# Cross-attention, routed low-rank branch, grouped-query attention and dequantised gated feed-forward block

A Trainium2 kernel in raw Bass, and a series of changes to it. Each change is traced through the code, then its result is given.

The sync queue streams weight and context chunks of 512 columns: the first eight into their own slots, the rest through the four-slot ring `raw`, each refill held by `lo_done`. ScalarE makes the high part of every chunk (`hi`, counted by `s_hi`). GpSimd (`lo`, counted by `s_lo`) and, for the context, VectorE (`ctx_lo`, counted by `s_loc`) make the low parts, and TensorE sums three products per pair. Layer normalisation passes each token tile through `headT` or `score` (in the last of its four passes, through `raw`): VectorE writes it (`s_xn`), TensorE transposes it (`s_xt`), ScalarE and VectorE split the result (`s_xhi`, `s_xlo`). Cross-attention, a routed low-rank branch, 64 grouped-query steps and 14 feed-forward units follow, each stage adding into `resid`. Engines are ordered only by explicit semaphore counts.

## The inputs

The reference program's inputs, by name, type and shape:

~~~text
x: float32 [8, 128, 512]
ctx_4096: float32 [8, 128, 512]
mask_1x1xSxS2_ff0: float32 [1, 1, 128, 128]
L0_xattn_Wq: float32 [512, 512]
L0_xattn_bq: float32 [512]
L0_xattn_Wk: float32 [512, 512]
L0_xattn_bk: float32 [512]
L0_ffn_W: float32 [512, 512]
L0_ffn_b: float32 [512]
L0_ffn_A: float32 [64, 512]
L0_ffn_B: float32 [512, 64]
L0_ffn_gate_w: float32 [4, 512]
L0_ffn_gate_b: float32 [4]
L1_xattn_q_proj_w: float32 [4096, 512]
L1_xattn_k_proj_w: float32 [1024, 512]
L1_xattn_v_proj_w: float32 [1024, 512]
L1_xattn_o_proj_w: float32 [512, 4096]
L1_xattn_q_norm_w: float32 [128]
L1_xattn_k_norm_w: float32 [128]
L1_ffn_gate_w: int32 [512, 1792]
L1_ffn_gate_z: int32 [4, 1792]
L1_ffn_gate_s: float32 [4, 1792]
L1_ffn_up_w: int32 [512, 1792]
L1_ffn_up_z: int32 [4, 1792]
L1_ffn_up_s: float32 [4, 1792]
L1_ffn_down_w: int32 [1792, 512]
L1_ffn_down_z: int32 [14, 512]
L1_ffn_down_s: float32 [14, 512]
~~~

## The kernel

This version passes the check below. Parts that the changes do not touch are left out, as marked.

~~~python
from contextlib import ExitStack
import concourse.bass as bass
from concourse import mybir
F32 = mybir.dt.float32
F32R = mybir.dt.float32r
I32 = mybir.dt.int32
ALU = mybir.AluOpType
ACT = mybir.ActivationFunctionType
AX_X = mybir.AxisListType.X
P = 128
T = 8
HALF = T // 2
D = 512
KT = D // P
TOK = T * P
NKV = 8
REP = 4
RANKS = (8, 16, 32, 64)
RMAX = RANKS[-1]
NR = len(RANKS)
F = 1792
UNITS = F // P
EPS = 1e-5
SCALE0 = 1.0 / float(D) ** 0.5
SCALE1 = 1.0 / float(P) ** 0.5
RING = 4
FIRST = 8
WQ0, WKEY, WFFN, WVAL = 12, 16, 24, 28
WGRP = 36
STEPS = NKV * T
DONE = T + STEPS
BODY = 2 * T
def cross_attention_ffn(nc, x, ctx, ctxT, wk0, wq0, bqk, wkey, wffn, wval, agT, bTb, gate_b, norm_w, mask,
                        wqo, ffn_w, ffn_z, up_s, gd_s, out):
    with ExitStack() as stack:
        def sb(name, shape, dt=F32):
            return stack.enter_context(nc.sbuf_tensor(name, shape, dt))
        def sem(name):
            return stack.enter_context(nc.semaphore(name))
# ... lines 40 to 80 left out
        QUART = KT * TOK
# ... lines 82 to 93 left out
        UW = 3 * D
        GATE, UP, DOWN = (slice(k * D, (k + 1) * D) for k in range(3))
        def unit_raw(par, which):
            a = par * (2 * UW + D) + which * UW
            return kv[:, a:a + (D if which == 2 else UW)]
        accT = kv[:, 2 * QUART:3 * QUART].rearrange("p (c n) -> p c n", c=KT)
        def unit_w(par, part):
            return split[:, par, part * D:(part + 1) * D]
        def unit_h(par, part):
            a = (2 * par + part) * TOK
            return split[:, 2:4, :].rearrange("p b n -> p (b n)")[:, a:a + TOK]
        def wbuf(b, part):
            return split[:, b, part * KT * D:(part + 1) * KT * D].rearrange("p (m n) -> p m n", m=KT)
        ctxT_hi = split[:, 2, :].rearrange("p (m n) -> p m n", m=KT)
        ctxT_lo = split[:, 3, :].rearrange("p (m n) -> p m n", m=KT)
        KQ_BANK = (0, 1, 2, 3, 6, 7)
        WQ_BUF, WO_BUF = (1, 2), (0, 3)
# ... lines 111 to 126 left out
        def chunk_raw(c):
            if c < FIRST:
                return kv[:, 3 * QUART + c * D:3 * QUART + (c + 1) * D]
            return raw[:, c % RING, :]
        def as32(ap):
            return ap.bitcast(F32)
        def heads(ap):
            return ap.rearrange("p (h n) -> p h n", h=REP)
        def over(col, n):
            return col.unsqueeze(2).to_broadcast([P, col.shape[1], n])
        def tile(t):
            return slice(t * P, (t + 1) * P)
        def ln_buf(k, t):
            return raw[:, t % RING, :] if k == 3 else (headT, score)[t % 2][:]
        def ln_bank(k, t):
            return bank[(4, 5, 0, 1, 4, 5, 7, 0)[t] if k == 3 else 4 + t % 2]
        LN_GROUPS = ((0, HALF), (HALF, T - 1), (T - 1, T))
        bank = [stack.enter_context(nc.psum_tensor(f"bank{i}", [P, D], F32)) for i in range(8)]
# ... lines 145 to 171 left out
        s_pe0 = sem("probs0_copied")
        s_pv0 = sem("pv0")
        s_at0 = sem("attended0")
        s_ka = sem("key_product")
# ... lines 176 to 235 left out
        def lo_done(eng, c):
            if isinstance(c, int) and c < WQ0 and c % 3:
                eng.wait_ge(s_loc, c - c // 3)
            elif isinstance(c, int) and c < WQ0:
                eng.wait_ge(s_lo, c // 3 + 1)
            else:
                eng.wait_ge(s_lo, c - WQ0 + KT + 1)
        def at(p, k):
            return k if p is None else BODY * p + k
        def unit_at(p, k):
            return k if p is None else 2 * p + k
        gate1 = (headT, sq)
        @block.sync
        def _(sp):
            def load(c, src):
                if c >= FIRST + RING:
                    lo_done(sp, c - RING)
                sp.dma_start(chunk_raw(c), src).then_inc(s_first[c] if c < FIRST else s_raw[c % RING], 16)
            for k in range(KT):
                load(3 * k, wk0[k])
                for h in range(2):
                    load(3 * k + 1 + h, ctxT[k, :, h * D:(h + 1) * D])
                if k in (1, 2):
                    half = slice(HALF * (k - 1), HALF * k)
                    sp.dma_start(resid[:, half, :], x[half].rearrange("b p d -> p b d")).then_inc(s_x[k - 1], 16)
            for dst, src in ((bias, bqk), (nw, norm_w), (mask_sb, mask), (gb, gate_b.to_broadcast([P, NR])),
                             (gds, gd_s)):
                sp.dma_start(dst[:], src).then_inc(s_small, 16)
            for c in range(WQ0, WGRP):
                w, c0 = [(w, c0) for w, c0 in ((wq0, WQ0), (wkey, WKEY), (wffn, WFFN), (wval, WVAL))
                         if c >= c0][-1]
                load(c, w[c - c0])
                if c == WKEY - 1:
                    sp.dma_start(ctxn, ctx.rearrange("b p d -> p b d")).then_inc(s_ctxn, 16)
                if c == WFFN - 1:
                    sp.wait_ge(s_pv0, T)
                    sp.dma_start(ag_sb, agT).then_inc(s_lora, 16)
                    sp.dma_start(btb_sb, bTb).then_inc(s_lora, 16)
            for k in range(2 * KT):
                load(WGRP + k, wqo[k])
            def next_group_chunk(i, p):
                c = WGRP + T + i
                lo_done(sp, WGRP + T + at(p, i) - RING)
                sp.dma_start(raw[:, c % RING, :], wqo[T + i if p is None else BODY * p + (T + i)]).then_inc(s_raw[c % RING], 16)
            with sp.Fori(0, STEPS // BODY - 1) as p:
                for j in range(BODY):
                    next_group_chunk(j, p)
            for i in range(STEPS - BODY, STEPS - T):
                next_group_chunk(i, None)
            def load_unit(i, par):
                for which, src in ((0, ffn_w[i]), (1, ffn_z[bass.ds(i, 1), :].to_broadcast([P, UW])),
                                   (2, up_s[bass.ds(i, 1), :].to_broadcast([P, D]))):
                    dst = unit_raw(par, which)
                    sp.dma_start(dst if which == 2 else dst.bitcast(I32), src).then_inc(s_uw[par], 16)
            for par in range(2):
                sp.wait_ge(s_c, T * -(-(par + 1) * (2 * UW + D) // TOK))
                load_unit(par, par)
            with sp.Fori(0, UNITS // 2 - 1) as p:
                for u in range(2):
                    sp.wait_ge(s_ud, 2 * p + u + 1)
                    sp.wait_ge(s_ul, 2 * p + u + 1)
                    load_unit(2 * p + u + 2, u)
            for t in range(T):
                sp.wait_ge(s_add, DONE + t + 1)
                sp.dma_start(out[t], resid[:, t, :]).then_inc(s_out, 16)
            sp.wait_ge(s_out, 16 * T)
        @block.gpsimd
        def _(pool):
# ... lines 304 to 309 left out
            pool.wait_ge(s_const, 4)
            def lo(c, n=None):
                pool.wait_ge(s_hi, (c if n is None else n) + 1)
                pool.tensor_tensor(chunk_dst(c, 1), chunk_raw(c), as32(chunk_dst(c, 0)),
                                   ALU.subtract).then_inc(s_lo, 1)
            def ln_rstd(k, h):
                n = 2 * k + h
                first, end = LN_GROUPS[h] if k == 3 else (HALF * h, HALF * (h + 1))
                cols, size = slice(first, end), end - first
                pool.wait_ge(s_ag, T * k + end)
                pool.tensor_tensor(veps[:, cols], mv[:, cols, 1], eps[:, 0:size], ALU.add).then_inc(s_ve, 1)
                pool.wait_ge(s_ve, n + 1)
                pool.tensor_tensor(rstd[:, cols], veps[:, cols], mhalf[:, 0:size], ALU.pow).then_inc(s_rstd, 1)
            def rms_of(par, n, s_in, s_mid, s_done):
                pool.wait_ge(s_in, n)
                pool.tensor_tensor(msq[:, par, :], ssq[:, par, :], eps[:, 0:REP], ALU.add).then_inc(s_mid, 1)
                pool.wait_ge(s_mid, n)
                pool.tensor_tensor(rms[:, par, :], msq[:, par, :], mhalf[:, 0:REP], ALU.pow).then_inc(s_done, 1)
            for k in range(2):
                lo(3 * k)
            ln_rstd(0, 0)
            lo(3 * 2)
            ln_rstd(0, 1)
            lo(3 * 3)
            for c in range(WQ0, WFFN):
                lo(c)
            ln_rstd(1, 0)
            for m in range(2 * T):
                rms_of(m % 2, m + 1, s_ks, s_km, s_kr)
                if m == 1:
                    ln_rstd(1, 1)
                if T + 1 <= m < T + 1 + KT:
                    lo(WFFN + m - (T + 1))
            for c in range(WVAL, WVAL + 2 * KT):
                lo(c)
            for h in range(2):
                ln_rstd(2, h)
            for c in range(WGRP, WGRP + KT):
                lo(c)
            def up_scale(i, p):
                n, par = unit_at(p, i), i % 2
                pool.wait_ge(s_us, n + 1)
                pool.tensor_tensor(unit_raw(par, 0)[:, UP], unit_raw(par, 1)[:, UP], unit_raw(par, 2), ALU.mult)\
                    .then_inc(s_um, 1)
            def up_lo(i, p):
                n, par = unit_at(p, i), i % 2
                pool.wait_ge(s_uh, n + 1)
                pool.tensor_tensor(unit_w(par, 2), unit_raw(par, 0)[:, UP], as32(unit_w(par, 1)), ALU.subtract)\
                    .then_inc(s_ul, 1)
            def hidden_lo(i, p, h):
                n, par = unit_at(p, i), i % 2
                pool.wait_ge(s_hh, 2 * n + h + 1)
                pool.tensor_tensor(unit_h(par, 1)[:, h * D:(h + 1) * D], norm[:, h, :],
                                   as32(unit_h(par, 0)[:, h * D:(h + 1) * D]), ALU.subtract).then_inc(s_hl, 1)
            def gate_add(i, p, h):
                g = (score, prob)[h]
                pool.wait_ge(s_g0, 2 * (2 * unit_at(p, i) + h) + 2)
                pool.tensor_tensor(g[:], g[:], gate1[h][:], ALU.add).then_inc(s_ga, 1)
            def unit(i, p):
                more = p is not None or i < UNITS - 1
                gate_add(i, p, 0)
                if i >= 1:
                    hidden_lo(i - 1, p, 1)
                if more:
                    up_scale(i + 1, p)
                gate_add(i, p, 1)
                hidden_lo(i, p, 0)
                if more:
                    up_lo(i + 1, p)
            def step(j, p):
                if 0 <= j + 3 and (p is not None or j + 3 < STEPS):
                    i = j + 3
                    rms_of(0, at(p, i) + 1, s_sq, s_ms, s_rr)
                if 0 <= j + 2 and (p is not None or j + 2 < STEPS):
                    i = j + 2
                    pool.wait_ge(s_ri, at(p, i) + 1)
                    pool.tensor_tensor(heads(prob[:]), heads(prob[:]), over(rinv[:, 0:REP], P), ALU.mult)\
                        .then_inc(s_pn, 1)
                if j == -1:
                    for c in range(WGRP + KT, WGRP + 2 * KT):
                        lo(c)
                if j >= 0 and (p is not None or j < STEPS - T):
                    lo(WGRP + T + j, WGRP + T + at(p, j))
            for j in range(-3, 0):
                step(j, None)
# ... lines 395 to 397 left out
            for j in range(STEPS - BODY, STEPS):
# ... lines 399 to 401 left out
                if j == STEPS - 5:
                    up_lo(0, None)
                    up_scale(1, None)
                if j == STEPS - 3:
                    up_lo(1, None)
                if j == STEPS - 4:
                    ln_rstd(3, 0)
            ln_rstd(3, 1)
            ln_rstd(3, 2)
            for h in range(2):
                gate_add(0, None, h)
            hidden_lo(0, None, 0)
            unit(1, None)
            with pool.Fori(0, UNITS // 2 - 2) as p:
                for u in range(2):
                    unit(u + 2, p)
            for i in range(UNITS - 2, UNITS):
                unit(i, None)
            hidden_lo(UNITS - 1, None, 1)
        @block.scalar
        def _(act):
            def hi(c, p=None):
                turn = (c - FIRST) // RING if p is None else (c - FIRST) // RING + p * (BODY // RING)
                if c < FIRST:
                    act.wait_ge(s_first[c], 16)
                else:
                    act.wait_ge(s_raw[c % RING], 16 * (turn + 1))
                act.activation(chunk_dst(c, 0), chunk_raw(c), ACT.Copy).then_inc(s_hi, 1)
            def ln_hi(k, t, keep=False):
                n = T * k + t
                act.wait_ge(s_xt, n + 1)
                src = ln_bank(k, t)[:].rearrange("p (m n) -> p m n", m=KT)
                if keep:
                    act.activation(xnT32[:, :, tile(t)], src, ACT.Copy)
                act.activation(xnT_hi[:, :, tile(t)], src, ACT.Copy).then_inc(s_xhi, 1)
            for c in range(WKEY):
                hi(c)
            act.wait_ge(s_small, 80)
            for n in range(4 * KT):
                m, h = (n % (2 * KT)) // 2, n % 2
                is_q = n // (2 * KT)
                act.wait_ge(s_kq, n + 1)
                dst = (k0T, q0T)[is_q]
                act.activation(dst[:, m, h * D:(h + 1) * D], bank[KQ_BANK[n % 6]][:], ACT.Identity,
                               bias=bias[:, KT * (1 - is_q) + m:KT * (1 - is_q) + m + 1]).then_inc(s_kqe, 1)
                if n < T:
                    ln_hi(0, n)
                if 2 * KT <= n < 3 * KT:
                    hi(WKEY + n - 2 * KT)
            for c in range(WKEY + KT, WFFN):
                hi(c)
            p0 = norm[:].rearrange("p a n -> p (a n)")
            for b in range(T):
                act.wait_ge(s_nm0, b // HALF + 1)
                act.activation(p0[:, tile(b)], bank[4 + b // HALF][:, tile(b % HALF)], ACT.Exp,
                               bias=nmax[:, b:b + 1], scale=SCALE0, accum_out=rsum[:, b:b + 1]).then_inc(s_ex0, 1)
            for h in range(2):
                act.wait_ge(s_pt0, HALF * (h + 1))
                act.activation((headT, sq)[h][:], bank[6 + h][:], ACT.Copy).then_inc(s_pe0, 1)
            def squares(src, par, s_done):
                for h in range(REP):
                    done = act.activation(sq[:, tile(h)], src[:, tile(h)], ACT.Square, scale=float(P) ** -0.5,
                                          accum_out=ssq[:, par, h:h + 1])
                done.then_inc(s_done, 1)
            act.wait_ge(s_wqk, 1)
            act.wait_ge(s_pv0, T)
            for m in range(2 * T + 2):
                if m < 2 * T:
                    act.wait_ge(s_ka, m + 1)
                    if m >= 2:
                        act.wait_ge(s_kr, m - 1)
                    if m >= 1:
                        act.wait_ge(s_ks, m)
                    squares(bank[6 + m % 2], m % 2, s_ks)
                if 5 <= m < 5 + T:
                    ln_hi(1, m - 5, keep=True)
                if m >= 2:
                    n = m - 2
                    act.wait_ge(s_kt, n + 1)
                    g0 = REP * (n // T)
                    act.activation(keyT.rearrange("p (g n) -> p g n", g=NKV)[:, g0:g0 + REP, tile(n % T)],
                                   heads(bank[2 + n % 2][:]), ACT.Copy, scale=wqk[:, 0:1]).then_inc(s_ke, 1)
                if T + 1 <= m < T + 1 + KT:
                    hi(WFFN + m - (T + 1))
            for c in range(WVAL, WVAL + KT):
                if c == WVAL:
                    act.wait_ge(s_ka, 2 * T)
                hi(c)
            for h in range(2):
                act.wait_ge(s_ht, HALF * (h + 1))
                act.activation(hmT[0:RMAX, h * D:(h + 1) * D], bank[4 + h][0:RMAX, :], ACT.Copy).then_inc(s_he, 1)
            act.wait_ge(s_w, T)
            for c in range(WVAL + KT, WGRP):
                hi(c)
            def copy_values(m):
                act.wait_ge(s_v, m + 1)
                vb, t = divmod(m, T)
                act.activation(val[:, t * NKV * P + vb * D:t * NKV * P + (vb + 1) * D], bank[6 + m % 2][:],
                               ACT.Copy).then_inc(s_ve1, 1)
            for m in range(2 * T - 3):
                copy_values(m)
                if 4 <= m < 4 + T:
                    ln_hi(2, m - 4)
                if T <= m < T + KT:
                    hi(WGRP + m - T)
            def step(j, p):
                def valid(k):
                    return 0 <= k and (p is not None or k < STEPS)
                if valid(j + 1):
                    i = j + 1
# ... lines 512 to 525 left out
                if valid(j + 2):
# ... lines 527 to 529 left out
                    for h in range(REP):
                        done = act.activation(prob[:, tile(h)], score[:, tile(h)], ACT.Exp, bias=nmax[:, h:h + 1],
                                              accum_out=rsum[:, h:h + 1])
                    done.then_inc(s_ex, 1)
                if j == -1:
                    copy_values(2 * T - 1)
                    for c in range(WGRP + KT, WGRP + 2 * KT):
                        hi(c)
                if j >= 0 and (p is not None or j < STEPS - T):
                    if j % T == KT:
                        act.wait_ge(s_f, at(p, j - KT) + 1)
                    hi(WGRP + T + j, p)
                if valid(j + 1):
                    act.wait_ge(s_e, at(p, j + 1) + 1)
                    act.activation(aoT_hi[:], bank[6][:], ACT.Copy).then_inc(s_ah, 1)
            def up_hi(i, p):
                n, par = unit_at(p, i), i % 2
                act.wait_ge(s_um, n + 1)
                if i >= 2:
                    act.wait_ge(s_u, 2 * (n - 1))
                act.activation(unit_w(par, 1), unit_raw(par, 0)[:, UP], ACT.Copy).then_inc(s_uh, 1)
# ... lines 551 to 566 left out
            def gate_scale(i, p, h):
                n, par = unit_at(p, i), i % 2
                if h == 0:
                    act.wait_ge(s_gs, n + 1)
                for k in range(2):
                    act.wait_ge(s_gp, KT * (2 * n + h) + k + 1)
                    if i >= 1 and k == 0:
                        act.wait_ge(s_hm, 2 * (n - 1) + h + 1)
                    if i >= 1 and k == 1:
                        act.wait_ge(s_ga, 2 * (n - 1) + h + 1)
                    act.activation((score, prob)[h][:] if k == 0 else gate1[h][:], bank[k][:], ACT.Copy,
                                   scale=gate_s[:, par, k:k + 1]).then_inc(s_g0, 1)
            def silu(i, p, h):
                n = unit_at(p, i)
                act.wait_ge(s_gc, 2 * (2 * n + h + 1))
                act.activation((score, prob)[h][:], (score, prob)[h][:], ACT.Silu).then_inc(s_si, 1)
            def gate_scales(i, p):
                act.activation(gate_s[:, i % 2, :], gds[:, bass.ds(unit_at(p, i), 1), 0:KT], ACT.Copy)\
                    .then_inc(s_gs, 1)
            def down_scales(i, p):
                act.activation(down_s[:, i % 2, :], gds[:, bass.ds(unit_at(p, i), 1), KT:2 * KT], ACT.Copy)\
                    .then_inc(s_ds, 1)
            def hidden_hi(i, p, h):
                n, par = unit_at(p, i), i % 2
                act.wait_ge(s_hm, 2 * n + h + 1)
                if i >= 2:
                    act.wait_ge(s_dn, T * (n - 2) + HALF * (h + 1))
                act.activation(unit_h(par, 0)[:, h * D:(h + 1) * D], norm[:, h, :], ACT.Copy).then_inc(s_hh, 1)
# ... lines 595 to 607 left out
            for t in range(HALF):
                ln_hi(3, t)
            gate_scales(0, None)
            gate_scale(0, None, 0)
            for t in range(HALF, T):
                ln_hi(3, t)
            silu(0, None, 0)
            down_scales(0, None)
# ... lines 616 to 627 left out
        def _(dve):
            def ln_tile_stats(t):
                dve.bn_stats(st[:, t, :], resid[:, t, :]).then_inc(s_st, 1)
            def ln_stats(k, h, first=None, end=None, done=0):
                first, end = HALF * h if first is None else first, HALF * (h + 1) if end is None else end
                for t in range(first + done, end):
                    ln_tile_stats(t)
                for t in range(first, end):
                    dve.wait_ge(s_st, T * k + t + 1)
                    dve.bn_aggr(mv[:, t, :], st[:, t, :]).then_inc(s_ag, 1)
            def ln_norm(k, t):
                n = T * k + t
                group = [h for h, (first, _) in enumerate(LN_GROUPS) if t >= first][-1] if k == 3 else t // HALF
                dve.wait_ge(s_rstd, 2 * k + group + 1)
                ring = RING if k == 3 else 2
                if n >= ring and not (k == 3 and t < ring):
                    dve.wait_ge(s_xt, n - ring + 1)
                dve.tensor_scalar(ln_buf(k, t), resid[:, t, :], mv[:, t, 0:1], rstd[:, t:t + 1],
                                  ALU.subtract, ALU.mult).then_inc(s_xn, 1)
            def ln_lo(k, t):
                n = T * k + t
                dve.wait_ge(s_xhi, n + 1)
                dve.tensor_tensor(xnT_lo[:, :, tile(t)], ln_bank(k, t)[:].rearrange("p (m n) -> p m n", m=KT),
                                  as32(xnT_hi[:, :, tile(t)]), ALU.subtract).then_inc(s_xlo, 1)
            def ctx_lo(c):
                dve.wait_ge(s_hi, c + 1)
                dve.tensor_tensor(chunk_dst(c, 1), chunk_raw(c), as32(chunk_dst(c, 0)), ALU.subtract)\
                    .then_inc(s_loc, 1)
            for k in range(KT):
                for h in range(2):
                    ctx_lo(3 * k + 1 + h)
                if k in (1, 2):
                    dve.wait_ge(s_x[k - 1], 16)
                    ln_stats(0, k - 1)
            dve.wait_ge(s_small, 80)
            dve.tensor_tensor(wqk[:], nw[:, 0:1], nw[:, 1:2], ALU.mult).then_inc(s_wqk, 1)
            for t in range(T + 1):
                if t < T:
                    ln_norm(0, t)
                if t >= 1:
                    ln_lo(0, t - 1)
            for h in range(2):
                cols = slice(HALF * h, HALF * (h + 1))
                dve.wait_ge(s_sc0, HALF * (h + 1))
                dve.tensor_reduce(rinv[:, cols], heads(bank[4 + h][:]), AX_X, ALU.max).then_inc(s_mx0, 1)
                dve.wait_ge(s_mx0, h + 1)
                dve.tensor_scalar(nmax[:, cols], rinv[:, cols], -SCALE0, None, ALU.mult).then_inc(s_nm0, 1)
            dve.wait_ge(s_nm0, 2)
            for h in range(2):
                cols = slice(HALF * h, HALF * (h + 1))
                dve.wait_ge(s_ex0, HALF * (h + 1))
                dve.reciprocal(rinv[:, cols], rsum[:, cols]).then_inc(s_ri0, 1)
            for b in range(T):
                dve.wait_ge(s_ri0, b // HALF + 1)
                dve.wait_ge(s_pv0, b + 1)
                dve.scalar_tensor_tensor(out=resid[:, b, :], in0=bank[b % 4][:], scalar=rinv[:, b:b + 1],
                                         in1=resid[:, b, :], op0=ALU.mult, op1=ALU.add).then_inc(s_at0, 1)
                if b % HALF == HALF - 1:
                    dve.wait_ge(s_at0, b + 1)
                    ln_stats(1, b // HALF)
            dve.memset(hmT[RMAX:RMAX + 1, :], 1.0).then_inc(s_one, 1)
            for m in range(2 * T + 1):
                if 3 <= m < 3 + T:
                    ln_norm(1, m - 3)
                if m >= 1:
                    n = m - 1
# ... lines 694 to 698 left out
                if 5 <= m < 5 + T:
                    ln_lo(1, m - 5)
            for h in range(2):
                cols = slice(HALF * h, HALF * (h + 1))
                src = bank[6 + h][:, 0:HALF * (RMAX + NR)].rearrange("p (b n) -> p b n", b=HALF)
                dve.wait_ge(s_h, HALF * (h + 1))
                dve.tensor_copy(hs[:, cols, :], src[:, :, 0:RMAX])
                dve.tensor_tensor(sc[:, cols, :], src[:, :, RMAX:RMAX + NR],
                                  gb[:].unsqueeze(1).to_broadcast([P, HALF, NR]), ALU.add).then_inc(s_rt, 1)
            dve.wait_ge(s_rt, 2)
            dve.tensor_copy(pmax[:, :, 0], sc[:, :, 0]).then_inc(s_rt, 1)
            for r in range(1, NR):
                dve.wait_ge(s_rt, 2 + r)
                dve.tensor_tensor(pmax[:, :, r], pmax[:, :, r - 1], sc[:, :, r], ALU.max).then_inc(s_rt, 1)
            dve.wait_ge(s_rt, 2 + NR)
            dve.tensor_tensor(ind[:], pmax[:, :, 0:NR - 1],
                              pmax[:, :, NR - 1:NR].to_broadcast([P, T, NR - 1]), ALU.is_lt).then_inc(s_rt, 1)
            dve.wait_ge(s_rt, 3 + NR)
            for r in range(1, NR):
                rows = slice(RANKS[r - 1], RANKS[r])
                dve.tensor_tensor(hs[:, :, rows], hs[:, :, rows],
                                  ind[:, :, r - 1:r].to_broadcast([P, T, RANKS[r] - RANKS[r - 1]]), ALU.mult)\
                    .then_inc(s_rt, 1)
            for t in range(T):
                dve.wait_ge(s_w, t + 1)
                dve.tensor_tensor(resid[:, t, :], bank[t % 4][:], resid[:, t, :], ALU.add).then_inc(s_add, 1)
                if t % HALF == HALF - 1:
                    dve.wait_ge(s_add, t + 1)
                    ln_stats(2, t // HALF)
            for t in range(T + 1):
                if t < T:
                    ln_norm(2, t)
                if t >= 1:
                    ln_lo(2, t - 1)
            def add_out(j, p):
                dve.wait_ge(s_f, at(p, j) + 1)
                dve.tensor_tensor(resid[:, j % T, :], bank[7][:], resid[:, j % T, :], ALU.add).then_inc(s_add, 1)
            def step(j, p):
                def valid(k):
                    return 0 <= k and (p is not None or k < STEPS)
                if valid(j + 1):
                    i = j + 1
# ... lines 741 to 744 left out
                if valid(j + 2):
# ... lines 746 to 748 left out
                    dve.scalar_tensor_tensor(out=heads(score[:]), in0=heads(bank[2][:]), scalar=SCALE1,
                                             in1=mask_sb[:].unsqueeze(1).to_broadcast([P, REP, P]),
                                             op0=ALU.mult, op1=ALU.add).then_inc(s_sm, 1)
                    dve.wait_ge(s_sm, at(p, i) + 1)
# ... lines 753 to 775 left out
            def sub_up(i, p):
                n, par = unit_at(p, i), i % 2
                turn = n // 2 if p is None else p + i // 2
                dve.wait_ge(s_uw[par], 48 * (turn + 1))
                zero = unit_raw(par, 1)[:, UP]
                dve.tensor_tensor(zero, unit_raw(par, 0)[:, UP].bitcast(I32), zero.bitcast(I32), ALU.subtract)\
                    .then_inc(s_us, 1)
            def sub(par, cols, part, done):
                dve.tensor_tensor(unit_w(par, part), unit_raw(par, 0)[:, cols].bitcast(I32),
                                  unit_raw(par, 1)[:, cols].bitcast(I32), ALU.subtract).then_inc(done, 1)
            def sub_gate(i, p):
                if i >= 2:
                    dve.wait_ge(s_gp, 2 * KT * (unit_at(p, i) - 1))
                sub(i % 2, GATE, 0, s_ug)
            def sub_down(i, p):
                if i >= 2:
                    dve.wait_ge(s_dn, T * (unit_at(p, i) - 1))
                sub(i % 2, DOWN, 3, s_ud)
# ... lines 794 to 813 left out
            def gate_sum(i, p, h, k):
                n, par = unit_at(p, i), i % 2
                g = (score, prob)[h]
                dve.wait_ge(s_gp, KT * (2 * n + h) + k + 1)
                if k == 2:
                    dve.wait_ge(s_ga, 2 * n + h + 1)
                else:
                    dve.wait_ge(s_gc, 2 * (2 * n + h) + 1)
                dve.scalar_tensor_tensor(out=g[:], in0=bank[k][:], scalar=gate_s[:, par, k:k + 1], in1=g[:],
                                         op0=ALU.mult, op1=ALU.add).then_inc(s_gc, 1)
            def hidden_up(i, p, h):
                n = unit_at(p, i)
                dve.wait_ge(s_si, 2 * n + h + 1)
                dve.wait_ge(s_u, 2 * n + h + 1)
                if i >= 1:
                    dve.wait_ge(s_hl, 2 * (n - 1) + h + 1)
                dve.tensor_tensor(norm[:, h, :], (score, prob)[h][:], bank[6 + h][:], ALU.mult).then_inc(s_hm, 1)
            def add_down(i, p, h, c):
                if i < 0:
                    return
                n, dst, scale = unit_at(p, i), accT[:, c, h * D:(h + 1) * D], down_s[:, i % 2, c:c + 1]
                if h == 0 and c == 0:
                    dve.wait_ge(s_ds, n + 1)
                dve.wait_ge(s_dn, T * n + HALF * h + c + 1)
                if i == 0 and p is None:
                    dve.tensor_scalar(dst, bank[4 + c % 2][:], scale, None, ALU.mult).then_inc(s_acc, 1)
                else:
                    dve.scalar_tensor_tensor(out=dst, in0=bank[4 + c % 2][:], scalar=scale, in1=dst,
                                             op0=ALU.mult, op1=ALU.add).then_inc(s_acc, 1)
            def unit(i, p):
                sub_down(i, p)
                more = p is not None or i < UNITS - 1
                for h in range(2):
# ... lines 847 to 849 left out
                    add_down(i - 1, p, h, 1)
                    if h == 0 and more:
                        sub_up(i + 1, p)
                    hidden_up(i, p, h)
                    add_down(i - 1, p, h, 2)
                    add_down(i - 1, p, h, 3)
                    if h == 0 and more:
                        sub_gate(i + 1, p)
            ln_lo(3, 0)
            dve.wait_ge(s_add, T + STEPS - 1)
            ln_stats(3, 1, end=T - 1, done=2)
            for t in range(1, HALF):
                ln_lo(3, t)
            add_out(STEPS - 1, None)
            dve.wait_ge(s_add, T + STEPS)
            ln_stats(3, 1, first=T - 1)
            for t in range(HALF, T):
                ln_norm(3, t)
            for t in range(HALF, T):
                ln_lo(3, t)
                if t == HALF + 1:
                    gate_sum(0, None, 0, 2)
# ... lines 872 to 885 left out
            for t in range(T):
                dve.wait_ge(s_ot, t + 1)
                dve.tensor_tensor(resid[:, t, :], bank[t % 4][:], resid[:, t, :], ALU.add).then_inc(s_add, 1)
        @block.tensor
        def _(pe):
            def three(dst, l_hi, l_lo, r_hi, r_lo, first, last):
                pe.matmul(dst, l_hi, r_hi, start=first, stop=False)
                pe.matmul(dst, l_hi, r_lo, start=False, stop=False)
                return pe.matmul(dst, l_lo, r_hi, start=False, stop=last)
            def ln_transpose(k, t):
                n = T * k + t
                pe.wait_ge(s_xn, n + 1)
                if k == 3 and t == T - 2:
                    pe.wait_ge(s_add, T + STEPS)
                elif k == 3 and t == T - 1:
                    pe.wait_ge(s_g0, 1)
                elif k == 3 and t >= HALF:
                    pe.wait_ge(s_xlo, n - 3)
                elif n >= 2 and not (k == 3 and t < HALF):
                    pe.wait_ge(s_xlo, n - 1)
                for m in range(KT):
                    done = pe.transpose(ln_bank(k, t)[:, tile(m)], ln_buf(k, t)[:, tile(m)], ident[:])
                done.then_inc(s_xt, 1)
            pe.wait_ge(s_const, 4)
            def kq0(n, k):
                m, h = (n % (2 * KT)) // 2, n % 2
                is_q = n // (2 * KT)
                r_hi, r_lo = ((ctxT_hi, ctxT_lo), (xnT_hi, xnT_lo))[is_q]
                done = three(bank[KQ_BANK[n % 6]][:], wbuf(is_q, 0)[:, k, tile(m)], wbuf(is_q, 1)[:, k, tile(m)],
                             r_hi[:, k, h * D:(h + 1) * D], r_lo[:, k, h * D:(h + 1) * D], k == 0, k == KT - 1)
                if k == KT - 1:
                    done.then_inc(s_kq, 1)
            for k in range(KT):
                for c in (3 * k, 3 * k + 2):
                    lo_done(pe, c)
                for n in range(6):
                    kq0(n, k)
                    if k == KT - 1:
                        ln_transpose(0, n)
            for n in range(6, 4 * KT):
                if n == 2 * KT:
                    lo_done(pe, WKEY - 1)
                    pe.wait_ge(s_xlo, T)
                pe.wait_ge(s_kqe, n - 5)
                for k in range(KT):
                    kq0(n, k)
                if n < T:
                    ln_transpose(0, n)
            pe.wait_ge(s_kqe, 4 * KT)
            for b in range(T):
                for m in range(KT):
                    done = pe.matmul(bank[4 + b // HALF][:, tile(b % HALF)], q0T[:, m, tile(b)], k0T[:, m, tile(b)],
                                     start=(m == 0), stop=(m == KT - 1))
                done.then_inc(s_sc0, 1)
            p0 = norm[:].rearrange("p a n -> p (a n)")
            for b in range(T):
                pe.wait_ge(s_ex0, b + 1)
                pe.transpose(bank[6 + b // HALF][:, tile(b % HALF)], p0[:, tile(b)], ident[:]).then_inc(s_pt0, 1)
            pe.wait_ge(s_ctxn, 16)
            for b in range(T):
                pe.wait_ge(s_pe0, b // HALF + 1)
                if b >= 4:
                    pe.wait_ge(s_at0, b - 3)
                pe.matmul(bank[b % 4][:], (headT, sq)[b // HALF][:, tile(b % HALF)], ctxn[:, b, :],
                          start=True, stop=True).then_inc(s_pv0, 1)
            def dense(t):
                for k in range(KT):
                    three(bank[t % 4][:], xnT_hi[:, k, tile(t)], xnT_lo[:, k, tile(t)],
                          wbuf(0, 0)[:, k, :], wbuf(0, 1)[:, k, :], k == 0, False)
            for m in range(2 * T + 2):
                if m < 2 * T:
                    kb, t = divmod(m, T)
                    if t == 0:
                        lo_done(pe, WKEY + KT * (kb + 1) - 1)
                    if m >= 2:
                        pe.wait_ge(s_kn, m - 1)
# ... lines 962 to 969 left out
                if 4 <= m < 4 + T:
                    ln_transpose(1, m - 4)
                if m >= 2:
                    n = m - 2
# ... lines 974 to 983 left out
            for t in range(T):
                for k in range(KT):
                    c = (t % HALF) * (RMAX + NR)
                    done = pe.matmul(bank[6 + t // HALF][:, c:c + RMAX + NR], xnT32[:, k, tile(t)], ag_sb[:, k, :],
                                     start=(k == 0), stop=(k == KT - 1))
                done.then_inc(s_h, 1)
            def routed(t):
                pe.matmul(bank[t % 4][:], hmT[:, tile(t)], btb_sb, start=False, stop=True).then_inc(s_w, 1)
            pe.wait_ge(s_ke, 2 * T)
            for t in range(2, HALF):
                dense(t)
            pe.wait_ge(s_rt, 3 + NR + NR - 1)
            for t in range(T):
                pe.transpose(bank[4 + t // HALF][0:RMAX, tile(t % HALF)], hs[:, t, :], ident[:]).then_inc(s_ht, 1)
# ... lines 998 to 1005 left out
            def values(m):
                vb, t = divmod(m, T)
                if t == 0:
                    lo_done(pe, WVAL + KT * (vb + 1) - 1)
                if m >= 2:
                    pe.wait_ge(s_ve1, m - 1)
                for k in range(KT):
                    done = three(bank[6 + m % 2][:], ctxT_hi[:, k, tile(t)], ctxT_lo[:, k, tile(t)],
                                 wbuf(1 - vb, 0)[:, k, :], wbuf(1 - vb, 1)[:, k, :], k == 0, k == KT - 1)
                done.then_inc(s_v, 1)
            for m in range(2 * T - 3):
                values(m)
                if 3 <= m < 3 + T:
                    ln_transpose(2, m - 3)
            pe.wait_ge(s_xlo, 3 * T)
            pe.wait_ge(s_add, T)
            def step(j, p):
                def valid(k):
                    return 0 <= k and (p is not None or k < STEPS)
# ... lines 1025 to 1105 left out
            def up(i, p, h):
                n, par = unit_at(p, i), i % 2
                if h == 0:
                    pe.wait_ge(s_ul, n + 1)
                if i >= 1:
                    pe.wait_ge(s_hm, 2 * (n - 1) + h + 1)
                for k in range(KT):
                    done = three(bank[6 + h][:], unit_w(par, 1)[:, tile(k)], unit_w(par, 2)[:, tile(k)],
                                 xnT_hi[:, k, h * D:(h + 1) * D], xnT_lo[:, k, h * D:(h + 1) * D],
                                 k == 0, k == KT - 1)
                done.then_inc(s_u, 1)
# ... lines 1117 to 1131 left out
            def unit(i, p):
                for h in range(2):
                    gate(i, p, h)
                    down(i - 1, p, h, (0, 1))
                    up(i, p, h)
                    down(i - 1, p, h, (2, 3))
# ... lines 1138 to 1163 left out
def _program(nc, shapes):
    args = {n: nc.dram_tensor(f"in_{n}_dram", s, d, kind="ExternalInput").ap() for n, s, d in shapes}
    args["out"] = nc.dram_tensor("out_0_dram", (T, P, D), F32, kind="ExternalOutput").ap()
    cross_attention_ffn(nc, **args)
# ... lines 1168 to 1172 left out
    def rows(w):
        return w.T
    def blocks(w, n):
        return w.reshape(-1, P, w.shape[1] // n, n).transpose(2, 0, 1, 3)
    def units(w):
        return w.reshape(KT, P, UNITS, P).transpose(2, 1, 0, 3).reshape(UNITS, P, D)
    def unit_rows(w):
        return w.reshape(KT, UNITS, P).transpose(1, 0, 2).reshape(UNITS, D)
# ... lines 1181 to 1212 left out
~~~

## The check

Each version is built for the chip and then run in the instruction-level simulator with its race detector on. The run must end, and the outputs must be finite and agree with the reference within bounds. A version can fail by a data race (a PSUM bank conflict among them), a semaphore race, a deadlock, NaN or inf, wrong values, a read of memory that it has not written, or a refusal by the build. The simulator fills memory that was never written with NaN and refuses most reads of bytes that still belong to an earlier tile.

## Change 1, to the kernel above

~~~diff
--- before.py
+++ after.py
@@ -255,12 +255,6 @@
                 load(3 * k, wk0[k])
                 for h in range(2):
                     load(3 * k + 1 + h, ctxT[k, :, h * D:(h + 1) * D])
-                if k in (1, 2):
-                    half = slice(HALF * (k - 1), HALF * k)
-                    sp.dma_start(resid[:, half, :], x[half].rearrange("b p d -> p b d")).then_inc(s_x[k - 1], 16)
-            for dst, src in ((bias, bqk), (nw, norm_w), (mask_sb, mask), (gb, gate_b.to_broadcast([P, NR])),
-                             (gds, gd_s)):
-                sp.dma_start(dst[:], src).then_inc(s_small, 16)
             for c in range(WQ0, WGRP):
                 w, c0 = [(w, c0) for w, c0 in ((wq0, WQ0), (wkey, WKEY), (wffn, WFFN), (wval, WVAL))
                          if c >= c0][-1]
@@ -420,6 +414,13 @@
             hidden_lo(UNITS - 1, None, 1)
         @block.scalar
         def _(act):
+            act.dma_start(resid[:, 0:HALF, :], x[0:HALF].rearrange("b p d -> p b d")).then_inc(s_x[0], 16)
+            act.dma_start(resid[:, HALF:T, :], x[HALF:T].rearrange("b p d -> p b d")).then_inc(s_x[1], 16)
+            act.dma_start(bias[:], bqk).then_inc(s_small, 16)
+            act.dma_start(nw[:], norm_w).then_inc(s_small, 16)
+            act.dma_start(mask_sb[:], mask).then_inc(s_small, 16)
+            act.dma_start(gb[:], gate_b.to_broadcast([P, NR])).then_inc(s_small, 16)
+            act.dma_start(gds[:], gd_s).then_inc(s_small, 16)
             def hi(c, p=None):
                 turn = (c - FIRST) // RING if p is None else (c - FIRST) // RING + p * (BODY // RING)
                 if c < FIRST:
@@ -434,7 +435,7 @@
                 if keep:
                     act.activation(xnT32[:, :, tile(t)], src, ACT.Copy)
                 act.activation(xnT_hi[:, :, tile(t)], src, ACT.Copy).then_inc(s_xhi, 1)
-            for c in range(WKEY):
+            for c in range(WQ0):
                 hi(c)
             act.wait_ge(s_small, 80)
             for n in range(4 * KT):
@@ -446,6 +447,8 @@
                                bias=bias[:, KT * (1 - is_q) + m:KT * (1 - is_q) + m + 1]).then_inc(s_kqe, 1)
                 if n < T:
                     ln_hi(0, n)
+                if 2 <= n < 2 + KT:
+                    hi(WQ0 + n - 2)
                 if 2 * KT <= n < 3 * KT:
                     hi(WKEY + n - 2 * KT)
             for c in range(WKEY + KT, WFFN):
~~~

The change issues the loads of resid and the five small tensors from ScalarE's queue instead of the sync queue, and moves hi for the WQ0 chunks into the loop over n. Two things are to be checked: whether hi for chunks WQ0 to WKEY - 1 completes without a circular wait through s_kq, s_lo and s_raw, and whether every reader of the moved loads waits for their full count.

`for c in range(WQ0)` takes `s_hi` to 12, and `hi(WQ0 + n - 2)` at n = 2 to 5 takes it to 16, before `hi(WKEY + n - 2 * KT)` begins at n = 8. Loads 12 to 15 wait for `s_loc` at 6, `s_lo` at 4, `s_loc` at 7 and `s_loc` at 8, all owed to chunks 8 to 11, which the opening loop has served. The iterations need `s_kq` of 3 to 6, which come from the first six products. Transpose n of those needs `s_xlo` at n - 1, owed to `ln_hi` of iteration n - 2. TensorE asks for `s_lo` at 8 only at n = 8. Every wait points backward, so no circle forms.

The two loads of `resid` each bring their own `s_x` to 16, and VectorE waits for 16 before `ln_stats(0, k - 1)`. Five small loads bring `s_small` to 80. ScalarE waits for 80 before reading `bias`, VectorE before `wqk`, hence before `mask_sb` and `gb`; `gds` is read later on ScalarE. Each wait asks for the whole sum, so all data has landed whichever queue issued it.

Verdict: it passes the check.

Result: the version passed the check.

## Change 2, on top of change 1

~~~diff
--- before.py
+++ after.py
@@ -435,7 +435,7 @@
                 if keep:
                     act.activation(xnT32[:, :, tile(t)], src, ACT.Copy)
                 act.activation(xnT_hi[:, :, tile(t)], src, ACT.Copy).then_inc(s_xhi, 1)
-            for c in range(WQ0):
+            for c in range(WKEY):
                 hi(c)
             act.wait_ge(s_small, 80)
             for n in range(4 * KT):
~~~

The change extends ScalarE's opening hi loop from the chunks below WQ0 to those below WKEY and leaves hi(WQ0 + n - 2) in the loop over n. Two things are to be checked: whether each s_hi value waited for in lo identifies the one chunk it is meant for, and whether raw still holds chunk WQ0 + n - 2 whenever hi reads it.

`for c in range(WKEY)` makes 16 increments of `s_hi`, one each for chunks 0 to 15. `hi(WQ0 + n - 2)` at n = 2 to 5 then repeats chunks 12 to 15 and takes the count to 20. `hi(WKEY + n - 2 * KT)` serves chunk 16 only at n = 8, as increment 21. Yet `lo(16)` waits for `s_hi` at 17, which the repeat of chunk 12 supplies. GpSimd would subtract a high part that has not been made.

`raw` slot 0 takes chunks 8, 12 and 16. The sync queue's load of chunk 16 waits in `lo_done(sp, 12)` for `s_lo` at 5. `lo(12)` supplies that once the opening loop has brought `s_hi` to 13, so the slot may be refilled before the loop over n.

The repeated `hi(12)` at n = 2 waits for `s_raw[0]` at 16 * 2 = 32, already met by chunks 8 and 12. It reads `raw` while chunk 16 is landing or has landed, with no wait for 48. This race precedes the false `lo(16)`, since the seventeenth increment is raised by that very read.

Verdict: it fails with a data race.

Result: the version failed with a data race.

~~~text
RaceCondition: Single-core race (core 0)
READ(raw) without proper synchronization with prior op WRITE(raw) that updates raw_loaded0 to 48, but this READ only waited on raw_loaded0 >= 32. The prior op is SDMA packets on HWDGE queue of SP (qSPDynamicHW) engines 0,1,2,3,4,5,6,7,8,9,10,11,12,13,14,15 (#17 on engine 0).
Prior Instruction I-74 :  SP DMACopy wait:S[chunk_lo]>=5 out=[dt.float32@raw_set:[[2048, 128], [1, 512]]] in=[dt.float32@in_wkey_dram_set:[[512, 128], [1, 512]]] queue=qSPDynamicHW mode=Copy oob_is_err=True cce_op=AluOpType.bypass single_packet=False ant_dge_precooked=True  update:S[raw_loaded0]+=16
[cut]
~~~

## Change 3, on top of change 1

~~~diff
--- before.py
+++ after.py
@@ -255,6 +255,12 @@
                 load(3 * k, wk0[k])
                 for h in range(2):
                     load(3 * k + 1 + h, ctxT[k, :, h * D:(h + 1) * D])
+                if k in (1, 2):
+                    half = slice(HALF * (k - 1), HALF * k)
+                    sp.dma_start(resid[:, half, :], x[half].rearrange("b p d -> p b d")).then_inc(s_x[k - 1], 16)
+            for dst, src in ((bias, bqk), (nw, norm_w), (mask_sb, mask), (gb, gate_b.to_broadcast([P, NR])),
+                             (gds, gd_s)):
+                sp.dma_start(dst[:], src).then_inc(s_small, 16)
             for c in range(WQ0, WGRP):
                 w, c0 = [(w, c0) for w, c0 in ((wq0, WQ0), (wkey, WKEY), (wffn, WFFN), (wval, WVAL))
                          if c >= c0][-1]
@@ -447,8 +453,6 @@
                                bias=bias[:, KT * (1 - is_q) + m:KT * (1 - is_q) + m + 1]).then_inc(s_kqe, 1)
                 if n < T:
                     ln_hi(0, n)
-                if 2 <= n < 2 + KT:
-                    hi(WQ0 + n - 2)
                 if 2 * KT <= n < 3 * KT:
                     hi(WKEY + n - 2 * KT)
             for c in range(WKEY + KT, WFFN):
~~~

The change restores the sync queue's loads of resid and the five small tensors, keeps ScalarE's loads of the same, and removes hi(WQ0 + n - 2) from the loop over n. Two things are to be checked: whether hi runs for every chunk from WQ0 to WKEY - 1 before lo_done(pe, WKEY - 1), and whether s_x at 16 and s_small at 80 mean that no load of those buffers is outstanding.

`for c in range(WQ0)` takes `s_hi` to 12, and the next call is `hi(WKEY + n - 2 * KT)` at n = 8. Chunks 12 to 15 have no call, so `lo(12)` waits for 13 and `s_lo` stays at 4. TensorE at n = 8 needs `s_lo` at 8 before it can raise `s_kq` to 9; ScalarE needs that 9 before its next `hi`. This is a deadlock, but it lies far into the products.

ScalarE's first two instructions load both halves of `resid`, with no wait. The sync queue loads the same halves at k = 1 and k = 2, also without a wait on `s_x`. Two queues thus write the same bytes of `resid` unordered, right at the start, which is why this race is met first.

The totals become 32 for each `s_x` and 160 for `s_small`. The Trainium skill's DMA page says that two transfers in flight on one semaphore fill each other's count. VectorE's 16 can be eight engines from each load, leaving part of `resid` unloaded although both carry the same `x`.

Verdict: it fails with a data race.

Result: the version failed with a data race.

~~~text
RaceCondition: Single-core race (core 0)
WRITE(resid) without proper synchronization with prior op WRITE(resid) that updates x_loaded0 to 16, but this WRITE only waited on x_loaded0 >= 0. Both are SDMA packets (numbered per (queue, engine) ring, over the whole run, in the order their producers registered them): prior is packets on HWDGE queue of Activation (qActDynamicHW) engines 0,1,2,3,4,5,6,7,8,9,10,11,12,13,14,15 (#0 on engine 0); current is packets on HWDGE queue of SP (qSPDynamicHW) engines 0,1,2,3,4,5,6,7,8,9,10,11,12,13,14,15 (#6 on engine 0): different DMA queues, and nothing but a waited semaphore orders packets across queu [cut]
[cut]
~~~
